# A change to a kernel

A Trainium2 kernel in raw Bass. Each change is traced through the code before it is run; then its result is given, and at the end why.

## The inputs

From the reference program:

~~~python
kernel_name = 'mk_cond_seq_d2_seqx_r2_309a82'
~~~

The reference program's inputs, by name, type and shape:

~~~text
x: float32 [128, 128, 512]
itok_B_0_7: int32 [128]
condB_theta: float32 [128]
condB_phi: float32 [128]
L0_cond_Wi: float32 [8, 512, 2048]
L0_cond_bi: float32 [8, 2048]
L0_cond_Wo: float32 [8, 2048, 512]
L0_cond_bo: float32 [8, 512]
L0_cond_gamma: float32 [8, 512]
L0_cond_beta: float32 [8, 512]
~~~

## The kernel

This version passes the check below.

~~~python
import concourse.bass as bass
from concourse import mybir
from contextlib import ExitStack
F32 = mybir.dt.float32
F16 = mybir.dt.float16
I32 = mybir.dt.int32
ALU = mybir.AluOpType
ACT = mybir.ActivationFunctionType
AX = mybir.AxisListType
ADD_LANES = bass.bass_isa.ReduceOp.add
P = 128
BANK = 512
LN_EPS = 1e-12
EXP1 = 1 << 23
EXP2 = 1 << 24
SCALE, INVERSE, BOUND = 204, 50, 65
SCALE_F, INVERSE_F = 268, -14
TWO_PI_PARTS = (6.28125, 0.0019350051879882812, 3.0199159819567e-07)
TO_INTEGER = 1.5 * 2.0 ** 23
BELOW_PI = 3.1415925
class Steps:
    def __init__(self, engine, sem):
        self.engine, self.sem, self.n = engine, sem, 0
    def step(self, ins):
        ins.then_inc(self.sem, 1)
        self.n += 1
        self.engine.wait_ge(self.sem, self.n)
    def clear(self):
        self.engine.sem_clear(self.sem)
        self.n = 0
def expert_mlp_rotate_kernel(nc, x, itok, theta, phi, Wi, bi, Wo, bo, gamma, beta, out):
    S, T, H = x.shape
    E, _, I = Wi.shape
    KH, KI = H // P, I // P
    NB = I // BANK
    GC = KI // NB
    Q = 4
    QN = H * I // P // Q
    XB = 4
    assert T == P and S == P and H == BANK and E % 2 == 0 and NB == Q == KH
    ctx = ExitStack()
    with ctx:
        def sb(name, shape, dt=F32):
            return ctx.enter_context(nc.sbuf_tensor(name, shape, dt))
        def pb(name, shape, dt=F32):
            return ctx.enter_context(nc.psum_tensor(name, shape, dt))
        def sem(name):
            return ctx.enter_context(nc.semaphore(name))
        wi16 = sb("wi16", [P, 2, 2, KH, I], F16)
        wo16 = sb("wo16", [P, 2, 2, KI, H], F16)
        staged = sb("staged", [P, 2, QN])
        bi_all = sb("bi_all", [P, 2, I])
        bgb_all = sb("bgb_all", [P, 2, 3, H])
        hid = sb("hid", [P, I])
        hT16 = sb("hT16", [P, 2, 2, GC, P], F16)
        xbuf = sb("xbuf", [P, XB, H])
        xs = sb("xs", [P, H])
        xT16 = sb("xT16", [P, 2, KH, P], F16)
        y = sb("y", [P, H])
        turned = sb("turned", [P, H])
        rot = sb("rot", [P, S, 8])
        ident = sb("ident", [P, P])
        tab = sb("tab", [1, 3 * S + 2 * E + 1], I32)
        BATCH, RANK, BUF, EXPERT, BEFORE = 0, S, 2 * S, 3 * S, 3 * S + E
        tok = sb("tok", [P, 6])
        SS, SX, SH, ZS, TM, TB = (tok[:, j:j + 1] for j in range(6))
        inv = sb("inv", [P, XB, 2])
        ISX, ISH = range(2)
        ex = sb("ex", [P, 2, 4])
        IWI, AWI, NBI, IWO = range(4)
        wscale = sb("wscale", [P, 2])
        ln = sb("ln", [P, 16])
        consts = sb("consts", [P, 6], I32)
        pool_s = sb("pool_s", [P, 4])
        boot_ss = sb("boot_ss", [P, 2 * Q + 3])
        z_ps = pb("z_ps", [P, NB, BANK])
        hT_ps = pb("hT_ps", [P, 2, BANK])
        xT_ps = pb("xT_ps", [P, BANK])
        o_ps = pb("o_ps", [P, BANK])
        keys_i = hid[:, 0:129].bitcast(I32)
        iota_i = hid[:, 132:261].bitcast(I32)
        keys_e = hid[:, 264:393]
        keys_k = hid[:, 396:525]
        iota_f = hid[:, 528:657]
        less = hid[:, 660:788]
        onehot = hid[:, 792:920]
        onehot_r = hid[:, 924:924 + E]
        after_r = hid[:, 940:940 + E + 1]
        ones = hid[:, 960:961]
        cols = hid[:, 964:980]
        angle = hid[:, 980:1010]
        spread = hid[:, 1024:1024 + 4 * P]
        s_idx = sem("s_idx")
        s_iota = sem("s_iota")
        s_ident = sem("s_ident")
        s_pool = sem("s_pool")
        s_dve = sem("s_dve")
        s_act = sem("s_act")
        s_ang = sem("s_ang")
        s_sin = sem("s_sin")
        s_less = sem("s_less")
        s_rankp = sem("s_rankp")
        s_onehot = sem("s_onehot")
        s_tabp = sem("s_tabp")
        s_tables = sem("s_tables")
        s_braw = [sem(f"s_braw{i}") for i in range(2 * Q)]
        s_bsq = sem("s_bsq")
        s_bsum = sem("s_bsum")
        s_bscale = sem("s_bscale")
        s_bhi = sem("s_bhi")
        s_bias = [sem(f"s_bias{i}") for i in range(2)]
        s_stage = [sem(f"s_stage{i}") for i in range(2)]
        s_unstage = [sem(f"s_unstage{i}") for i in range(2)]
        s_wi = sem("s_wi")
        s_wo = sem("s_wo")
        s_x = sem("s_x")
        s_y = sem("s_y")
        s_sq = sem("s_sq")
        s_sx = sem("s_sx")
        s_xs = sem("s_xs")
        s_xT = sem("s_xT")
        s_xhi = sem("s_xhi")
        s_xlo = sem("s_xlo")
        s_g1 = sem("s_g1")
        s_z = sem("s_z")
        s_gelu = sem("s_gelu")
        s_hs = sem("s_hs")
        s_hT = sem("s_hT")
        s_hhi = sem("s_hhi")
        s_hlo = sem("s_hlo")
        s_g2 = sem("s_g2")
        s_res = sem("s_res")
        s_done = sem("s_done")
        block = ctx.enter_context(nc.Block())
        def slot_value(engine, table, s, top):
            return engine.value_load(tab[0:1, bass.ds(s + table, 1)], min_val=0, max_val=top)
        def pipeline(engine, iteration):
            iteration(-1)
            iteration(0)
            iteration(1)
            with engine.Fori(2, S - 2) as s:
                iteration(s, True)
            for s in range(S - 2, S + 2):
                iteration(s)
        def there(s, d, inner):
            return inner or 0 <= s + d < S
        @block.sync
        def _(sp):
            sp.dma_start(keys_i[:, 0:S], itok.partition_broadcast(P)).then_inc(s_idx, 16)
            sp.dma_start(keys_i[:, S:S + 1], itok.rearrange("(p o) -> p o", o=1)).then_inc(s_idx, 16)
            sp.dma_start(angle[:, 0:1], theta.rearrange("(p o) -> p o", o=1)).then_inc(s_idx, 16)
            sp.dma_start(angle[:, 1:2], phi.rearrange("(p o) -> p o", o=1)).then_inc(s_idx, 16)
            def weight_quarter(m, e, q):
                if m == 0:
                    return Wi[bass.ds(e, 1), q * P:(q + 1) * P, :].rearrange("e p n -> p (e n)")
                rows = slice(q * GC * P, (q + 1) * GC * P)
                return Wo[bass.ds(e, 1), rows, :].rearrange("e (c p) n -> p (e c) n", p=P)
            def quarter_view(region, m):
                return region if m == 0 else region.rearrange("p (c n) -> p c n", n=H)
            def load_biases(e, b):
                sp.dma_start(bi_all[:, b, :], bi[bass.ds(e, 1), :].broadcast_to([P, I])).then_inc(s_bias[b], 16)
                for j, v in enumerate((bo, gamma, beta)):
                    sp.dma_start(bgb_all[:, b, j, :], v[bass.ds(e, 1), :].broadcast_to([P, H])).then_inc(s_bias[b], 16)
            sp.wait_ge(s_tables, 1)
            e0 = slot_value(sp, EXPERT, 0, E - 1)
            for m, w in enumerate((wi16, wo16)):
                raw = w[:, 1].rearrange("p a k n -> p (a k n)").bitcast(F32)
                for q in range(Q):
                    sp.dma_start(quarter_view(raw[:, q * QN:(q + 1) * QN], m),
                                 weight_quarter(m, e0, q)).then_inc(s_braw[m * Q + q], 16)
                if m == 0:
                    load_biases(e0, 0)
            def rank(r, b, nth):
                if not (isinstance(r, int) and r == 1):
                    sp.wait_ge(s_done, slot_value(sp, BEFORE, r - 1, S + 1))
                e = slot_value(sp, EXPERT, r, E - 1)
                load_biases(e, b)
                j = 0
                for m in range(2):
                    for again in range(2):
                        for q in range(Q):
                            used = (r - 1) * (2 * Q) + j // 2
                            if not isinstance(used, int) or used > 0:
                                sp.wait_ge(s_unstage[j % 2], used)
                            sp.dma_start(quarter_view(staged[:, j % 2, :], m),
                                         weight_quarter(m, e, q)).then_inc(s_stage[j % 2], 16)
                            j += 1
            rank(1, 1, 0)
            with sp.Fori(1, E // 2) as i:
                rank(i * 2, 0, i)
                rank(i * 2 + 1, 1, i)
        @block.gpsimd
        def _(pool):
            g = nc.gpsimd
            chain = Steps(pool, s_pool)
            g.iota(iota_i[:, 0:S], [[1, S]], base=0, channel_multiplier=0)
            g.iota(iota_i[:, S:S + 1], [[1, 1]], base=0, channel_multiplier=1)
            for j, c in enumerate((EXP2, EXP1, SCALE * EXP1, INVERSE * EXP1, (INVERSE + 30) * EXP1,
                                   BOUND * EXP1)):
                last = g.memset(consts[:, j:j + 1], c)
            last.then_inc(s_iota, 1)
            chain.step(g.memset(ident[:], 0.0))
            g.affine_select(out=ident[:], in_=ident[:], compare_op=ALU.not_equal, fill=1.0, base=0,
                            pattern=[[-1, P]], channel_multiplier=1).then_inc(s_ident, 1)
            def scale_of(ss, scale_out, outs, chain):
                c = consts
                chain.step(g.tensor_tensor(pool_s[:, 1:2].bitcast(I32), ss.bitcast(I32), c[:, 0:1], ALU.divide))
                chain.step(g.tensor_tensor(pool_s[:, 2:3].bitcast(I32), pool_s[:, 1:2].bitcast(I32), c[:, 1:2], ALU.mult))
                t = pool_s[:, 2:3].bitcast(I32)
                if scale_out is not None:
                    chain.step(g.tensor_tensor(scale_out.bitcast(I32), c[:, 2:3], t, ALU.subtract))
                for o, j in outs:
                    chain.step(g.tensor_tensor(o.bitcast(I32), t, c[:, j:j + 1], ALU.add))
            def scales(what, ss, b, chain):
                col = lambda k: ex[:, b, k:k + 1]
                if what == "wi":
                    scale_of(ss, wscale[:, 0:1], [(col(IWI), 3), (col(AWI), 4)], chain)
                elif what == "wo":
                    scale_of(ss, wscale[:, 1:2], [(col(IWO), 3)], chain)
                else:
                    scale_of(ss, None, [(col(NBI), 5)], chain)
            for n, what in enumerate(("wi", "bi", "wo")):
                pool.wait_ge(s_bsum, n + 1)
                ss = boot_ss[:, 2 * Q + n:2 * Q + n + 1]
                if what != "bi":
                    chain.step(g.partition_all_reduce(pool_s[:, 0:1], ss, P, ADD_LANES))
                    ss = pool_s[:, 0:1]
                scales(what, ss, 0, chain)
                g.engine_nop().then_inc(s_bscale, 1)
            PIECE = 1024
            def rank(r, b, nth):
                chain.clear()
                boot = isinstance(r, int) and r == 1
                before = None if boot else slot_value(pool, BEFORE, r - 1, S + 1)
                def quarter(j):
                    pool.wait_ge(s_stage[j % 2], 16)
                    pool.sem_clear(s_stage[j % 2])
                    return staged[:, j % 2, :]
                def fold(acc):
                    w = QN // 2
                    while w:
                        chain.step(g.tensor_tensor(acc[:, 0:w], acc[:, 0:w], acc[:, w:2 * w], ALU.add))
                        w //= 2
                    return acc[:, 0:1]
                j = 0
                for m, w in enumerate((wi16, wo16)):
                    hi = w[:, b, 0].rearrange("p k n -> p (k n)")
                    lo = w[:, b, 1].rearrange("p k n -> p (k n)")
                    room = lo.bitcast(F32)
                    acc, sq = room[:, 0:QN], room[:, QN:2 * QN]
                    for q in range(Q):
                        raw = quarter(j)
                        if j == 0 and boot:
                            pool.wait_ge(s_wo, 1)
                        elif j == 0:
                            pool.wait_ge(s_done, before)
                        for at in range(0, QN, PIECE):
                            p = slice(at, at + PIECE)
                            to = (acc if q == 0 else sq)[:, p]
                            ins = g.tensor_tensor(to, raw[:, p], raw[:, p], ALU.mult)
                            chain.step(ins)
                            if q:
                                chain.step(g.tensor_tensor(acc[:, p], acc[:, p], sq[:, p], ALU.add))
                        g.engine_nop().then_inc(s_unstage[j % 2], 1)
                        j += 1
                    fold(acc)
                    chain.step(g.partition_all_reduce(pool_s[:, 0:1], acc[:, 0:1], P, ADD_LANES))
                    scales(("wi", "wo")[m], pool_s[:, 0:1], b, chain)
                    if m == 0:
                        pool.wait_ge(s_bias[b], nth * 64 + 64)
                        chain.step(g.tensor_tensor(acc, bi_all[:, b, :], bi_all[:, b, :], ALU.mult))
                        fold(acc)
                        scales("bi", acc[:, 0:1], b, chain)
                    for q in range(Q):
                        raw = quarter(j)
                        for at in range(0, QN, PIECE):
                            p, o = slice(at, at + PIECE), slice(q * QN + at, q * QN + at + PIECE)
                            s = wscale[:, m:m + 1]
                            chain.step(g.tensor_scalar(hi[:, o], raw[:, p], s, 1.0, ALU.mult, ALU.mult))
                            chain.step(g.tensor_scalar(raw[:, p], raw[:, p], s, 1.0, ALU.mult, ALU.mult))
                            chain.step(g.tensor_tensor(lo[:, o], raw[:, p], hi[:, o], ALU.subtract))
                        g.engine_nop().then_inc(s_unstage[j % 2], 1)
                        j += 1
                    g.engine_nop().then_inc((s_wi, s_wo)[m], 1)
            rank(1, 1, 0)
            with pool.Fori(1, E // 2) as i:
                rank(i * 2, 0, i)
                rank(i * 2 + 1, 1, i)
        @block.scalar
        def _(act):
            a = nc.scalar
            chain = Steps(act, s_act)
            act.wait_ge(s_ang, 1)
            a.activation(angle[:, 20:24], angle[:, 16:20], ACT.Sin).then_inc(s_sin, 1)
            act.wait_ge(s_tables, 1)
            def load_x(s, b):
                act.dma_start(xbuf[:, bass.ds(s % XB, 1), :].rearrange("p a n -> p (a n)"),
                              x[bass.ds(b, 1), :, :].rearrange("a t n -> t (a n)")).then_inc(s_x, 16)
            def iteration(s, inner=False):
                if there(s, 2, inner):
                    b = slot_value(act, BATCH, s + 2, S - 1)
                if there(s, 1, inner):
                    act.wait_ge(s_x, (s + 2) * 16)
                    if inner or s >= 0:
                        act.wait_ge(s_xT, s + 1)
                if there(s, 2, inner):
                    if inner or s >= 2:
                        act.wait_ge(s_res, s - 1)
                    load_x(s + 2, b)
                if there(s, 1, inner):
                    xv = xbuf[:, bass.ds((s + 1) % XB, 1), :].rearrange("p a n -> p (a n)")
                    a.activation(xs[:], xv, ACT.Square, accum_out=SS).then_inc(s_sq, 1)
                    act.wait_ge(s_sx, 1)
                    act.sem_clear(s_sx)
                    a.activation(xs[:], xv, ACT.Copy, scale=SX).then_inc(s_xs, 1)
                def hi_group(n):
                    G = (s - 1) * NB + n
                    act.wait_ge(s_hT, G + 1)
                    if inner or G >= 2:
                        act.wait_ge(s_g2, G - 1)
                    a.activation(hT16[:, n % 2, 0].rearrange("p c t -> p (c t)"), hT_ps[:, n % 2, :],
                                 ACT.Copy).then_inc(s_hhi, 1)
                def gelu_bank(n):
                    hb = hid[:, n * BANK:(n + 1) * BANK]
                    act.wait_ge(s_z, s * NB + n + 1)
                    a.activation(hb, hb, ACT.Gelu).then_inc(s_gelu, 1)
                    act.wait_ge(s_gelu, s * NB + n + 1)
                    a.activation(hb, hb, ACT.Copy, scale=SH).then_inc(s_hs, 1)
                if there(s, -1, inner):
                    hi_group(0)
                    hi_group(1)
                if there(s, 1, inner):
                    act.wait_ge(s_xT, s + 2)
                    a.activation(xT16[:, 0].rearrange("p k t -> p (k t)"), xT_ps[:],
                                 ACT.Copy).then_inc(s_xhi, 1)
                if there(s, -2, inner):
                    b = slot_value(act, BATCH, s - 2, S - 1)
                    act.wait_ge(s_done, s)
                    act.dma_start(out[bass.ds(b, 1), :, :].rearrange("a t n -> t (a n)"),
                                  y[:]).then_inc(s_y, 16)
                if there(s, 0, inner):
                    gelu_bank(0)
                if there(s, -1, inner):
                    hi_group(2)
                if there(s, 0, inner):
                    gelu_bank(1)
                if there(s, -1, inner):
                    hi_group(3)
                if there(s, 0, inner):
                    gelu_bank(2)
                    gelu_bank(3)
            load_x(0, slot_value(act, BATCH, 0, S - 1))
            raws = [w[:, 1].rearrange("p a k n -> p (a k n)").bitcast(F32) for w in (wi16, wo16)]
            his = [w[:, 0, 0].rearrange("p k n -> p (k n)") for w in (wi16, wo16)]
            drop = z_ps[:].rearrange("p b n -> p (b n)")
            def squares(src, n):
                chain.step(a.activation(drop, src, ACT.Square, accum_out=boot_ss[:, n:n + 1]))
                a.nop().then_inc(s_bsq, 1)
            def hi_parts(m):
                act.wait_ge(s_bscale, (1, 3)[m])
                for q in range(Q):
                    c = slice(q * QN, (q + 1) * QN)
                    a.activation(his[m][:, c], raws[m][:, c], ACT.Copy,
                                 scale=wscale[:, m:m + 1]).then_inc(s_bhi, 1)
            for q in range(Q):
                act.wait_ge(s_braw[q], 16)
                squares(raws[0][:, q * QN:(q + 1) * QN], q)
            act.wait_ge(s_bias[0], 64)
            squares(bi_all[:, 0, :], 2 * Q + 1)
            hi_parts(0)
            for q in range(Q):
                act.wait_ge(s_braw[Q + q], 16)
                squares(raws[1][:, q * QN:(q + 1) * QN], Q + q)
            hi_parts(1)
            pipeline(act, iteration)
            act.wait_ge(s_y, 16 * S)
        @block.vector
        def _(dve):
            v = nc.vector
            chain = Steps(dve, s_dve)
            step = chain.step
            v.memset(ones, 1.0).then_inc(s_done, 1)
            dve.wait_ge(s_idx, 64)
            dve.wait_ge(s_iota, 1)
            turns, r = angle[:, 4:6], angle[:, 8:10]
            step(v.tensor_scalar(turns, angle[:, 0:2], 1.0 / 6.283185307179586, TO_INTEGER, ALU.mult, ALU.add))
            step(v.tensor_scalar(turns, turns, -TO_INTEGER, None, ALU.add))
            step(v.tensor_copy(r, angle[:, 0:2]))
            for part in TWO_PI_PARTS:
                step(v.scalar_tensor_tensor(out=r, in0=turns, scalar=-part, in1=r, op0=ALU.mult, op1=ALU.add))
            step(v.tensor_scalar(angle[:, 18:20], r, BELOW_PI, -BELOW_PI, ALU.min, ALU.max))
            step(v.scalar_tensor_tensor(out=r, in0=angle[:, 18:20], scalar=-1.0, in1=angle[:, 18:20],
                                        op0=ALU.mult, op1=ALU.max))
            v.tensor_scalar(angle[:, 16:18], r, -1.0, 1.5707963267948966, ALU.mult, ALU.add).then_inc(s_ang, 1)
            step(v.tensor_copy(keys_e, keys_i))
            step(v.tensor_copy(iota_f, iota_i))
            step(v.tensor_scalar(keys_k, keys_e, 0.0, float(E), ALU.is_lt, ALU.mult))
            step(v.tensor_tensor(keys_e, keys_e, keys_k, ALU.add))
            step(v.tensor_scalar(keys_e, keys_e, 0.0, E - 1.0, ALU.max, ALU.min))
            step(v.scalar_tensor_tensor(out=keys_k, in0=keys_e, scalar=float(S), in1=iota_f, op0=ALU.mult, op1=ALU.add))
            pos, start, first, rank, fe = (cols[:, j:j + 1] for j in range(5))
            e_col, k_col, i_col = keys_e[:, S:S + 1], keys_k[:, S:S + 1], iota_f[:, S:S + 1]
            step(v.tensor_scalar(less, keys_k[:, 0:S], k_col, None, ALU.is_lt))
            step(v.reduce_sum(pos, less, AX.X))
            step(v.tensor_scalar(less, keys_e[:, 0:S], e_col, None, ALU.is_lt))
            step(v.reduce_sum(start, less, AX.X))
            step(v.tensor_tensor(first, pos, start, ALU.is_equal))
            step(v.tensor_tensor(fe, first, e_col, ALU.mult))
            step(v.tensor_scalar(onehot, iota_f[:, 0:S], pos, None, ALU.is_equal))
            v.tensor_scalar(less, keys_e[:, 0:S], e_col, None, ALU.is_gt).then_inc(s_less, 1)
            dve.wait_ge(s_rankp, 1)
            step(v.tensor_copy(rank, xT_ps[:, 0:1]))
            step(v.tensor_scalar(onehot_r, iota_f[:, 0:E], rank, None, ALU.is_equal))
            step(v.tensor_scalar(after_r, iota_f[:, 0:E + 1], rank, None, ALU.is_gt))
            v.engine_nop().then_inc(s_onehot, 1)
            dve.wait_ge(s_tabp, 1)
            v.tensor_copy(tab[0:1, BATCH:BATCH + S], xT_ps[0:1, 0:S])
            v.tensor_copy(tab[0:1, RANK:RANK + S], xT_ps[0:1, S:2 * S])
            v.tensor_copy(tab[0:1, EXPERT:EXPERT + E], xT_ps[0:1, 2 * S:2 * S + E])
            step(v.tensor_scalar(tab[0:1, BEFORE:BEFORE + E + 1], xT_ps[0:1, 3 * S:3 * S + E + 1], 1.0, None, ALU.add))
            step(v.tensor_scalar(tab[0:1, BUF:BUF + S], tab[0:1, RANK:RANK + S], 1, None, ALU.bitwise_and))
            v.engine_nop().then_inc(s_tables, 1)
            dve.wait_ge(s_sin, 1)
            for j in range(4):
                step(v.tensor_copy(spread[:, j * P:(j + 1) * P], angle[:, 20 + j:21 + j].to_broadcast([P, P])))
            v.engine_nop().then_inc(s_onehot, 1)
            dve.wait_ge(s_tabp, 2)
            for col, src, sign in ((0, 0, 1), (1, 0, 1), (2, 1, 1), (3, 1, 1), (4, 2, -1), (5, 2, 1), (6, 3, -1), (7, 3, 1)):
                step(v.tensor_scalar(rot[:, :, col], o_ps[:, src * S:(src + 1) * S], float(sign), None, ALU.mult))
            def row(tile, b, cols=slice(None)):
                return tile[:, bass.ds(b, 1), cols].rearrange("p a n -> p (a n)")
            def as_int(ap):
                return ap.bitcast(I32)
            def scale_x(s, inner):
                dve.wait_ge(s_sq, s + 1)
                if inner or s >= 1:
                    dve.wait_ge(s_xs, s)
                step(v.tensor_scalar(as_int(TM), as_int(SS), 24, None, ALU.logical_shift_right))
                step(v.tensor_scalar(as_int(row(inv, s % XB, slice(ISX, ISX + 1))), as_int(TM),
                                     float(EXP1), float(INVERSE * EXP1), ALU.mult, ALU.add))
                v.tensor_scalar(as_int(SX), as_int(TM), float(-EXP1), float(SCALE * EXP1),
                                ALU.mult, ALU.add).then_inc(s_sx, 1)
            def scale_h(s, b, inner):
                if inner or s >= 1:
                    dve.wait_ge(s_hs, s * NB)
                isx = row(inv, s % XB, slice(ISX, ISX + 1))
                ish = row(inv, s % XB, slice(ISH, ISH + 1))
                of = lambda k: row(ex, b, slice(k, k + 1))
                step(v.tensor_scalar(TB, isx, of(AWI), of(NBI), ALU.mult, ALU.add))
                step(v.tensor_scalar(as_int(TM), as_int(TB), 23, None, ALU.logical_shift_right))
                step(v.tensor_scalar(as_int(SH), as_int(TM), float(-EXP1), float(SCALE_F * EXP1), ALU.mult, ALU.add))
                step(v.tensor_scalar(as_int(ish), as_int(TM), float(EXP1), float(INVERSE_F * EXP1), ALU.mult, ALU.add))
                step(v.tensor_tensor(ZS, isx, of(IWI), ALU.mult))
            def z_bank(s, n, b, inner):
                dve.wait_ge(s_g1, s * NB + n + 1)
                if inner or s >= 1:
                    dve.wait_ge(s_hT, (s - 1) * NB + n + 1)
                hb = slice(n * BANK, (n + 1) * BANK)
                v.scalar_tensor_tensor(out=hid[:, hb], in0=z_ps[:, n, :], scalar=ZS,
                                       in1=row(bi_all, b, hb), op0=ALU.mult, op1=ALU.add).then_inc(s_z, 1)
            def lo_group(s, n):
                dve.wait_ge(s_hhi, (s) * NB + n + 1)
                v.tensor_tensor(hT16[:, n % 2, 1].rearrange("p c t -> p (c t)"), hT_ps[:, n % 2, :],
                                hT16[:, n % 2, 0].rearrange("p c t -> p (c t)"), ALU.subtract).then_inc(s_hlo, 1)
            os, mean, var, t, rstd = ln[:, 0:1], ln[:, 1:2], ln[:, 2:3], ln[:, 3:4], ln[:, 4:5]
            def residual(s, b, inner):
                dve.wait_ge(s_g2, (s + 1) * NB)
                if inner or s >= 1:
                    dve.wait_ge(s_y, s * 16)
                step(v.tensor_tensor(os, row(inv, s % XB, slice(ISH, ISH + 1)), row(ex, b, slice(IWO, IWO + 1)), ALU.mult))
                v.scalar_tensor_tensor(out=y[:], in0=o_ps[:], scalar=os, in1=row(xbuf, s % XB), op0=ALU.mult, op1=ALU.add).then_inc(s_res, 1)
            def finish(s, b):
                bgb = lambda j: bgb_all[:, bass.ds(b, 1), j, :].rearrange("p a n -> p (a n)")
                dve.wait_ge(s_res, s + 1)
                step(v.tensor_tensor(y[:], y[:], bgb(0), ALU.add))
                step(v.bn_stats(ln[:, 8:14], y[:]))
                step(v.bn_aggr(ln[:, 1:3], ln[:, 8:14]))
                step(v.tensor_scalar(var, var, LN_EPS, None, ALU.add))
                step(v.tensor_scalar(as_int(t), as_int(var), 1, None, ALU.logical_shift_right))
                step(v.tensor_scalar(as_int(rstd), as_int(t), -1.0, float(0x5F3759DF), ALU.mult, ALU.add))
                for _ in range(3):
                    step(v.scalar_tensor_tensor(out=t, in0=rstd, scalar=var, in1=rstd, op0=ALU.mult, op1=ALU.mult))
                    step(v.tensor_scalar(t, t, -0.5, 1.5, ALU.mult, ALU.add))
                    step(v.tensor_tensor(rstd, rstd, t, ALU.mult))
                step(v.tensor_scalar(y[:], y[:], mean, rstd, ALU.subtract, ALU.mult))
                step(v.tensor_tensor(y[:], y[:], bgb(1), ALU.mult))
                step(v.tensor_tensor(y[:], y[:], bgb(2), ALU.add))
                quads = lambda ap: ap.rearrange("p (d f) -> p d f", f=4)
                table = lambda k: rot[:, bass.ds(s, 1), k:k + 4].to_broadcast([P, H // 4, 4])
                step(v.tensor_tensor(quads(turned[:]), quads(y[:]), table(4), ALU.mult))
                step(v.tensor_tensor(quads(y[:]), quads(y[:]), table(0), ALU.mult))
                pairs = lambda ap: ap.rearrange("p (d f) -> p d f", f=2)
                step(v.tensor_tensor(pairs(y[:])[:, :, 0], pairs(y[:])[:, :, 0], pairs(turned[:])[:, :, 1], ALU.add))
                v.tensor_tensor(pairs(y[:])[:, :, 1], pairs(y[:])[:, :, 1], pairs(turned[:])[:, :, 0], ALU.add).then_inc(s_done, 1)
            def iteration(s, inner=False):
                chain.clear()
                if there(s, -2, inner):
                    b2 = slot_value(dve, BUF, s - 2, 1)
                    residual(s - 2, b2, inner)
                if there(s, 1, inner):
                    scale_x(s + 1, inner)
                if there(s, -2, inner):
                    finish(s - 2, b2)
                if there(s, 0, inner):
                    b = slot_value(dve, BUF, s, 1)
                    dve.wait_ge(s_wi, slot_value(dve, RANK, s, E - 1) + 1)
                    scale_h(s, b, inner)
                if there(s, -1, inner):
                    lo_group(s - 1, 0)
                    lo_group(s - 1, 1)
                if there(s, 1, inner):
                    dve.wait_ge(s_xhi, s + 2)
                    v.tensor_tensor(xT16[:, 1].rearrange("p k t -> p (k t)"), xT_ps[:],
                                    xT16[:, 0].rearrange("p k t -> p (k t)"), ALU.subtract).then_inc(s_xlo, 1)
                if there(s, 0, inner):
                    z_bank(s, 0, b, inner)
                if there(s, -1, inner):
                    lo_group(s - 1, 2)
                if there(s, 0, inner):
                    z_bank(s, 1, b, inner)
                if there(s, -1, inner):
                    lo_group(s - 1, 3)
                if there(s, 0, inner):
                    z_bank(s, 2, b, inner)
                    z_bank(s, 3, b, inner)
            raws = [w[:, 1].rearrange("p a k n -> p (a k n)").bitcast(F32) for w in (wi16, wo16)]
            his = [w[:, 0, 0].rearrange("p k n -> p (k n)") for w in (wi16, wo16)]
            los = [w[:, 0, 1].rearrange("p k n -> p (k n)") for w in (wi16, wo16)]
            def total(m):
                step(v.reduce_sum(boot_ss[:, 2 * Q + 2 * m:2 * Q + 2 * m + 1], boot_ss[:, m * Q:(m + 1) * Q], AX.X))
                v.engine_nop().then_inc(s_bsum, 1)
            def lo_parts(m):
                for q in range(Q):
                    c = slice(q * QN, (q + 1) * QN)
                    dve.wait_ge(s_bhi, m * Q + q + 1)
                    step(v.scalar_tensor_tensor(out=los[m][:, c], in0=raws[m][:, c], scalar=wscale[:, m:m + 1],
                                                in1=his[m][:, c], op0=ALU.mult, op1=ALU.subtract))
                v.engine_nop().then_inc((s_wi, s_wo)[m], 1)
            dve.wait_ge(s_bsq, Q)
            total(0)
            dve.wait_ge(s_bsq, Q + 1)
            v.engine_nop().then_inc(s_bsum, 1)
            dve.wait_ge(s_bscale, 2)
            lo_parts(0)
            dve.wait_ge(s_bsq, 2 * Q + 1)
            total(1)
            dve.wait_ge(s_bscale, 3)
            lo_parts(1)
            pipeline(dve, iteration)
        @block.tensor
        def _(pe):
            t = nc.tensor
            fe, first, rank = cols[:, 4:5], cols[:, 2:3], cols[:, 3:4]
            pe.wait_ge(s_less, 1)
            t.matmul(xT_ps[:, 0:1], less, first, start=True, stop=True).then_inc(s_rankp, 1)
            pe.wait_ge(s_onehot, 1)
            t.matmul(xT_ps[0:1, 0:S], iota_f[:, S:S + 1], onehot, start=True, stop=True)
            t.matmul(xT_ps[0:1, S:2 * S], rank, onehot, start=True, stop=True)
            t.matmul(xT_ps[0:1, 2 * S:2 * S + E], fe, onehot_r, start=True, stop=True)
            t.matmul(xT_ps[0:1, 3 * S:3 * S + E + 1], ones, after_r, start=True, stop=True).then_inc(s_tabp, 1)
            pe.wait_ge(s_onehot, 2)
            for j in range(4):
                last = t.matmul(o_ps[:, j * S:(j + 1) * S], spread[:, j * P:(j + 1) * P], onehot, start=True, stop=True)
            last.then_inc(s_tabp, 1)
            pe.wait_ge(s_tables, 1)
            pe.wait_ge(s_ident, 1)
            PASSES = ((1, 0), (0, 1), (0, 0))
            def transpose_h(s, n, inner):
                G = s * NB + n
                pe.wait_ge(s_hs, G + 1)
                if inner or G >= 2:
                    pe.wait_ge(s_hlo, G - 1)
                for c in range(GC):
                    last = t.transpose(hT_ps[:, n % 2, c * P:(c + 1) * P],
                                       hid[:, (n * GC + c) * P:(n * GC + c + 1) * P], ident[:])
                last.then_inc(s_hT, 1)
            def first_product(s, n, b, inner):
                if inner or s >= 1:
                    pe.wait_ge(s_z, (s - 1) * NB + n + 1)
                cs = slice(n * BANK, (n + 1) * BANK)
                for k in range(KH):
                    for a, w in PASSES:
                        last = t.matmul(z_ps[:, n, :], xT16[:, a, k, :], wi16[:, bass.ds(b, 1), w, k, cs],
                                        start=(k == 0 and (a, w) == PASSES[0]),
                                        stop=(k == KH - 1 and (a, w) == PASSES[-1]))
                last.then_inc(s_g1, 1)
            def second_product(s, n, b):
                pe.wait_ge(s_hlo, s * NB + n + 1)
                for c in range(GC):
                    for a, w in PASSES:
                        last = t.matmul(o_ps[:], hT16[:, n % 2, a, c, :], wo16[:, bass.ds(b, 1), w, n * GC + c, :],
                                        start=(n == 0 and c == 0 and (a, w) == PASSES[0]),
                                        stop=(n == NB - 1 and c == GC - 1 and (a, w) == PASSES[-1]))
                last.then_inc(s_g2, 1)
            def iteration(s, inner=False):
                if there(s, 0, inner):
                    b = slot_value(pe, BUF, s, 1)
                    pe.wait_ge(s_wi, slot_value(pe, RANK, s, E - 1) + 1)
                    pe.wait_ge(s_xlo, s + 1)
                    for n in range(NB - 1):
                        first_product(s, n, b, inner)
                if there(s, -1, inner):
                    transpose_h(s - 1, 0, inner)
                if there(s, 0, inner):
                    first_product(s, NB - 1, b, inner)
                if there(s, -1, inner):
                    transpose_h(s - 1, 1, inner)
                if there(s, 1, inner):
                    pe.wait_ge(s_xs, s + 2)
                    for k in range(KH):
                        last = t.transpose(xT_ps[:, k * P:(k + 1) * P], xs[:, k * P:(k + 1) * P], ident[:])
                    last.then_inc(s_xT, 1)
                if there(s, -1, inner):
                    b1 = slot_value(pe, BUF, s - 1, 1)
                    pe.wait_ge(s_wo, slot_value(pe, RANK, s - 1, E - 1) + 1)
                    if inner or s >= 2:
                        pe.wait_ge(s_res, s - 1)
                    second_product(s - 1, 0, b1)
                    transpose_h(s - 1, 2, inner)
                    second_product(s - 1, 1, b1)
                    transpose_h(s - 1, 3, inner)
                    second_product(s - 1, 2, b1)
                    second_product(s - 1, 3, b1)
            pipeline(pe, iteration)
_INS = ["x", "itok_B_0_7", "condB_theta", "condB_phi", "L0_cond_Wi", "L0_cond_bi", "L0_cond_Wo",
        "L0_cond_bo", "L0_cond_gamma", "L0_cond_beta"]
def kernel(**inputs):
    import numpy as np
    import concourse.bacc as bacc
    from concourse import mybir as mb
    from concourse.bass_utils import run_bass_kernel_spmd
    nc = bacc.Bacc("TRN2", target_bir_lowering=False, num_devices=1)
    arrays, args = {}, []
    for name in _INS:
        a = np.ascontiguousarray(inputs[name])
        arrays[f"in_{name}"] = a
        args.append(nc.dram_tensor(f"in_{name}", a.shape, mb.dt.from_np(a.dtype), kind="ExternalInput").ap())
    shape = arrays["in_x"].shape
    args.append(nc.dram_tensor("out", shape, mb.dt.float32, kind="ExternalOutput").ap())
    expert_mlp_rotate_kernel(nc, *args)
    result = run_bass_kernel_spmd(nc, [arrays], core_ids=[0])
    return result.results[0]["out"]
~~~

## The check

Each version is built for the chip and then run in the instruction-level simulator with its race detector on. The run must end, and the outputs must be finite and agree with the reference within bounds. A version can fail by a data race, a semaphore race, a deadlock, NaN or inf, wrong values, a read of memory that it has not written, or a refusal by the build. The simulator fills memory that was never written with NaN and refuses most reads of bytes that still belong to an earlier tile.

## Change 1, to the kernel above

~~~diff
--- before.py
+++ after.py
@@ -36,7 +36,8 @@
     GC = KI // NB
     Q = 4
     QN = H * I // P // Q
-    XB = 4
+    XB = 8
+    RB = 3
     assert T == P and S == P and H == BANK and E % 2 == 0 and NB == Q == KH
     ctx = ExitStack()
     with ctx:
@@ -50,7 +51,7 @@
         wo16 = sb("wo16", [P, 2, 2, KI, H], F16)
         staged = sb("staged", [P, 2, QN])
         bi_all = sb("bi_all", [P, 2, I])
-        bgb_all = sb("bgb_all", [P, 2, 3, H])
+        bgb_all = sb("bgb_all", [P, RB, 3, H])
         hid = sb("hid", [P, I])
         hT16 = sb("hT16", [P, 2, 2, GC, P], F16)
         xbuf = sb("xbuf", [P, XB, H])
@@ -60,8 +61,8 @@
         turned = sb("turned", [P, H])
         rot = sb("rot", [P, S, 8])
         ident = sb("ident", [P, P])
-        tab = sb("tab", [1, 3 * S + 2 * E + 1], I32)
-        BATCH, RANK, BUF, EXPERT, BEFORE = 0, S, 2 * S, 3 * S, 3 * S + E
+        tab = sb("tab", [1, 4 * S + 2 * E + 1], I32)
+        BATCH, RANK, BUF, BUF3, EXPERT, BEFORE = 0, S, 2 * S, 3 * S, 4 * S, 4 * S + E
         tok = sb("tok", [P, 6])
         SS, SX, SH, ZS, TM, TB = (tok[:, j:j + 1] for j in range(6))
         inv = sb("inv", [P, XB, 2])
@@ -130,10 +131,11 @@
         s_hlo = sem("s_hlo")
         s_g2 = sem("s_g2")
         s_res = sem("s_res")
+        s_ln = sem("s_ln")
         s_done = sem("s_done")
         block = ctx.enter_context(nc.Block())
-        def slot_value(engine, table, s, top):
-            return engine.value_load(tab[0:1, bass.ds(s + table, 1)], min_val=0, max_val=top)
+        def slot_value(engine, table, s, top, least=0):
+            return engine.value_load(tab[0:1, bass.ds(s + table, 1)], min_val=least, max_val=top)
         def pipeline(engine, iteration):
             iteration(-1)
             iteration(0)
@@ -157,10 +159,10 @@
                 return Wo[bass.ds(e, 1), rows, :].rearrange("e (c p) n -> p (e c) n", p=P)
             def quarter_view(region, m):
                 return region if m == 0 else region.rearrange("p (c n) -> p c n", n=H)
-            def load_biases(e, b):
+            def load_biases(e, b, b3):
                 sp.dma_start(bi_all[:, b, :], bi[bass.ds(e, 1), :].broadcast_to([P, I])).then_inc(s_bias[b], 16)
                 for j, v in enumerate((bo, gamma, beta)):
-                    sp.dma_start(bgb_all[:, b, j, :], v[bass.ds(e, 1), :].broadcast_to([P, H])).then_inc(s_bias[b], 16)
+                    sp.dma_start(bgb_all[:, b3, j, :], v[bass.ds(e, 1), :].broadcast_to([P, H])).then_inc(s_bias[b], 16)
             sp.wait_ge(s_tables, 1)
             e0 = slot_value(sp, EXPERT, 0, E - 1)
             for m, w in enumerate((wi16, wo16)):
@@ -169,12 +171,14 @@
                     sp.dma_start(quarter_view(raw[:, q * QN:(q + 1) * QN], m),
                                  weight_quarter(m, e0, q)).then_inc(s_braw[m * Q + q], 16)
                 if m == 0:
-                    load_biases(e0, 0)
+                    load_biases(e0, 0, 0)
             def rank(r, b, nth):
-                if not (isinstance(r, int) and r == 1):
-                    sp.wait_ge(s_done, slot_value(sp, BEFORE, r - 1, S + 1))
                 e = slot_value(sp, EXPERT, r, E - 1)
-                load_biases(e, b)
+                if isinstance(r, int) and r == 1:
+                    load_biases(e, b, r)
+                else:
+                    sp.wait_ge(s_res, slot_value(sp, BEFORE, r - 1, S, 1))
+                    load_biases(e, b, bass.ds(r % RB, 1))
                 j = 0
                 for m in range(2):
                     for again in range(2):
@@ -231,7 +235,7 @@
             def rank(r, b, nth):
                 chain.clear()
                 boot = isinstance(r, int) and r == 1
-                before = None if boot else slot_value(pool, BEFORE, r - 1, S + 1)
+                before = None if boot else slot_value(pool, BEFORE, r - 1, S, 1)
                 def quarter(j):
                     pool.wait_ge(s_stage[j % 2], 16)
                     pool.sem_clear(s_stage[j % 2])
@@ -253,7 +257,7 @@
                         if j == 0 and boot:
                             pool.wait_ge(s_wo, 1)
                         elif j == 0:
-                            pool.wait_ge(s_done, before)
+                            pool.wait_ge(s_res, before)
                         for at in range(0, QN, PIECE):
                             p = slice(at, at + PIECE)
                             to = (acc if q == 0 else sq)[:, p]
@@ -304,8 +308,8 @@
                     if inner or s >= 0:
                         act.wait_ge(s_xT, s + 1)
                 if there(s, 2, inner):
-                    if inner or s >= 2:
-                        act.wait_ge(s_res, s - 1)
+                    if inner or s >= 3:
+                        act.wait_ge(s_ln, s - 1)
                     load_x(s + 2, b)
                 if there(s, 1, inner):
                     xv = xbuf[:, bass.ds((s + 1) % XB, 1), :].rearrange("p a n -> p (a n)")
@@ -326,29 +330,32 @@
                     a.activation(hb, hb, ACT.Gelu).then_inc(s_gelu, 1)
                     act.wait_ge(s_gelu, s * NB + n + 1)
                     a.activation(hb, hb, ACT.Copy, scale=SH).then_inc(s_hs, 1)
-                if there(s, -1, inner):
+                back, here = there(s, -1, inner), there(s, 0, inner)
+                if back:
                     hi_group(0)
+                if here:
+                    gelu_bank(0)
+                if back:
                     hi_group(1)
                 if there(s, 1, inner):
                     act.wait_ge(s_xT, s + 2)
                     a.activation(xT16[:, 0].rearrange("p k t -> p (k t)"), xT_ps[:],
                                  ACT.Copy).then_inc(s_xhi, 1)
+                if here:
+                    gelu_bank(1)
+                if back:
+                    hi_group(2)
+                if here:
+                    gelu_bank(2)
+                if back:
+                    hi_group(3)
+                if here:
+                    gelu_bank(3)
                 if there(s, -2, inner):
                     b = slot_value(act, BATCH, s - 2, S - 1)
-                    act.wait_ge(s_done, s)
+                    act.wait_ge(s_done, s - 1)
                     act.dma_start(out[bass.ds(b, 1), :, :].rearrange("a t n -> t (a n)"),
                                   y[:]).then_inc(s_y, 16)
-                if there(s, 0, inner):
-                    gelu_bank(0)
-                if there(s, -1, inner):
-                    hi_group(2)
-                if there(s, 0, inner):
-                    gelu_bank(1)
-                if there(s, -1, inner):
-                    hi_group(3)
-                if there(s, 0, inner):
-                    gelu_bank(2)
-                    gelu_bank(3)
             load_x(0, slot_value(act, BATCH, 0, S - 1))
             raws = [w[:, 1].rearrange("p a k n -> p (a k n)").bitcast(F32) for w in (wi16, wo16)]
             his = [w[:, 0, 0].rearrange("p k n -> p (k n)") for w in (wi16, wo16)]
@@ -379,7 +386,7 @@
             v = nc.vector
             chain = Steps(dve, s_dve)
             step = chain.step
-            v.memset(ones, 1.0).then_inc(s_done, 1)
+            step(v.memset(ones, 1.0))
             dve.wait_ge(s_idx, 64)
             dve.wait_ge(s_iota, 1)
             turns, r = angle[:, 4:6], angle[:, 8:10]
@@ -417,7 +424,13 @@
             v.tensor_copy(tab[0:1, BATCH:BATCH + S], xT_ps[0:1, 0:S])
             v.tensor_copy(tab[0:1, RANK:RANK + S], xT_ps[0:1, S:2 * S])
             v.tensor_copy(tab[0:1, EXPERT:EXPERT + E], xT_ps[0:1, 2 * S:2 * S + E])
-            step(v.tensor_scalar(tab[0:1, BEFORE:BEFORE + E + 1], xT_ps[0:1, 3 * S:3 * S + E + 1], 1.0, None, ALU.add))
+            v.tensor_copy(tab[0:1, BEFORE:BEFORE + E + 1], xT_ps[0:1, 3 * S:3 * S + E + 1])
+            wrapped, reached = keys_e[0:1, 0:S], keys_k[0:1, 0:S]
+            step(v.tensor_copy(wrapped, xT_ps[0:1, S:2 * S]))
+            for m in range(RB, E, RB):
+                step(v.tensor_scalar(reached, xT_ps[0:1, S:2 * S], float(m), -float(RB), ALU.is_ge, ALU.mult))
+                step(v.tensor_tensor(wrapped, wrapped, reached, ALU.add))
+            step(v.tensor_copy(tab[0:1, BUF3:BUF3 + S], wrapped))
             step(v.tensor_scalar(tab[0:1, BUF:BUF + S], tab[0:1, RANK:RANK + S], 1, None, ALU.bitwise_and))
             v.engine_nop().then_inc(s_tables, 1)
             dve.wait_ge(s_sin, 1)
@@ -463,17 +476,19 @@
                 v.tensor_tensor(hT16[:, n % 2, 1].rearrange("p c t -> p (c t)"), hT_ps[:, n % 2, :],
                                 hT16[:, n % 2, 0].rearrange("p c t -> p (c t)"), ALU.subtract).then_inc(s_hlo, 1)
             os, mean, var, t, rstd = ln[:, 0:1], ln[:, 1:2], ln[:, 2:3], ln[:, 3:4], ln[:, 4:5]
-            def residual(s, b, inner):
+            def residual(s, inner):
+                b = slot_value(dve, BUF, s, 1)
                 dve.wait_ge(s_g2, (s + 1) * NB)
-                if inner or s >= 1:
-                    dve.wait_ge(s_y, s * 16)
                 step(v.tensor_tensor(os, row(inv, s % XB, slice(ISH, ISH + 1)), row(ex, b, slice(IWO, IWO + 1)), ALU.mult))
-                v.scalar_tensor_tensor(out=y[:], in0=o_ps[:], scalar=os, in1=row(xbuf, s % XB), op0=ALU.mult, op1=ALU.add).then_inc(s_res, 1)
-            def finish(s, b):
-                bgb = lambda j: bgb_all[:, bass.ds(b, 1), j, :].rearrange("p a n -> p (a n)")
+                xr = row(xbuf, s % XB)
+                v.scalar_tensor_tensor(out=xr, in0=o_ps[:], scalar=os, in1=xr, op0=ALU.mult, op1=ALU.add).then_inc(s_res, 1)
+            def normalise(s):
+                b3 = slot_value(dve, BUF3, s, RB - 1)
+                bgb = lambda j: bgb_all[:, bass.ds(b3, 1), j, :].rearrange("p a n -> p (a n)")
+                xr = row(xbuf, s % XB)
                 dve.wait_ge(s_res, s + 1)
-                step(v.tensor_tensor(y[:], y[:], bgb(0), ALU.add))
-                step(v.bn_stats(ln[:, 8:14], y[:]))
+                step(v.tensor_tensor(xr, xr, bgb(0), ALU.add))
+                step(v.bn_stats(ln[:, 8:14], xr))
                 step(v.bn_aggr(ln[:, 1:3], ln[:, 8:14]))
                 step(v.tensor_scalar(var, var, LN_EPS, None, ALU.add))
                 step(v.tensor_scalar(as_int(t), as_int(var), 1, None, ALU.logical_shift_right))
@@ -482,46 +497,56 @@
                     step(v.scalar_tensor_tensor(out=t, in0=rstd, scalar=var, in1=rstd, op0=ALU.mult, op1=ALU.mult))
                     step(v.tensor_scalar(t, t, -0.5, 1.5, ALU.mult, ALU.add))
                     step(v.tensor_tensor(rstd, rstd, t, ALU.mult))
-                step(v.tensor_scalar(y[:], y[:], mean, rstd, ALU.subtract, ALU.mult))
-                step(v.tensor_tensor(y[:], y[:], bgb(1), ALU.mult))
-                step(v.tensor_tensor(y[:], y[:], bgb(2), ALU.add))
+                step(v.tensor_scalar(xr, xr, mean, rstd, ALU.subtract, ALU.mult))
+                step(v.tensor_tensor(xr, xr, bgb(1), ALU.mult))
+                v.tensor_tensor(xr, xr, bgb(2), ALU.add).then_inc(s_ln, 1)
+            def rotate(s, inner):
                 quads = lambda ap: ap.rearrange("p (d f) -> p d f", f=4)
                 table = lambda k: rot[:, bass.ds(s, 1), k:k + 4].to_broadcast([P, H // 4, 4])
-                step(v.tensor_tensor(quads(turned[:]), quads(y[:]), table(4), ALU.mult))
-                step(v.tensor_tensor(quads(y[:]), quads(y[:]), table(0), ALU.mult))
                 pairs = lambda ap: ap.rearrange("p (d f) -> p d f", f=2)
+                xr = row(xbuf, s % XB)
+                dve.wait_ge(s_ln, s + 1)
+                step(v.tensor_tensor(quads(turned[:]), quads(xr), table(4), ALU.mult))
+                if inner or s >= 1:
+                    dve.wait_ge(s_y, s * 16)
+                step(v.tensor_tensor(quads(y[:]), quads(xr), table(0), ALU.mult))
                 step(v.tensor_tensor(pairs(y[:])[:, :, 0], pairs(y[:])[:, :, 0], pairs(turned[:])[:, :, 1], ALU.add))
                 v.tensor_tensor(pairs(y[:])[:, :, 1], pairs(y[:])[:, :, 1], pairs(turned[:])[:, :, 0], ALU.add).then_inc(s_done, 1)
             def iteration(s, inner=False):
                 chain.clear()
-                if there(s, -2, inner):
-                    b2 = slot_value(dve, BUF, s - 2, 1)
-                    residual(s - 2, b2, inner)
-                if there(s, 1, inner):
-                    scale_x(s + 1, inner)
-                if there(s, -2, inner):
-                    finish(s - 2, b2)
-                if there(s, 0, inner):
+                ahead, here = there(s, 1, inner), there(s, 0, inner)
+                back, last = there(s, -1, inner), there(s, -2, inner)
+                if last:
+                    residual(s - 2, inner)
+                if here:
                     b = slot_value(dve, BUF, s, 1)
                     dve.wait_ge(s_wi, slot_value(dve, RANK, s, E - 1) + 1)
                     scale_h(s, b, inner)
-                if there(s, -1, inner):
+                if ahead:
+                    scale_x(s + 1, inner)
+                if last:
+                    normalise(s - 2)
+                if back:
                     lo_group(s - 1, 0)
+                if here:
+                    z_bank(s, 0, b, inner)
+                if back:
                     lo_group(s - 1, 1)
-                if there(s, 1, inner):
+                if ahead:
                     dve.wait_ge(s_xhi, s + 2)
                     v.tensor_tensor(xT16[:, 1].rearrange("p k t -> p (k t)"), xT_ps[:],
                                     xT16[:, 0].rearrange("p k t -> p (k t)"), ALU.subtract).then_inc(s_xlo, 1)
-                if there(s, 0, inner):
-                    z_bank(s, 0, b, inner)
-                if there(s, -1, inner):
+                if here:
+                    z_bank(s, 1, b, inner)
+                if last:
+                    rotate(s - 2, inner)
+                if back:
                     lo_group(s - 1, 2)
-                if there(s, 0, inner):
-                    z_bank(s, 1, b, inner)
-                if there(s, -1, inner):
+                if here:
+                    z_bank(s, 2, b, inner)
+                if back:
                     lo_group(s - 1, 3)
-                if there(s, 0, inner):
-                    z_bank(s, 2, b, inner)
+                if here:
                     z_bank(s, 3, b, inner)
             raws = [w[:, 1].rearrange("p a k n -> p (a k n)").bitcast(F32) for w in (wi16, wo16)]
             his = [w[:, 0, 0].rearrange("p k n -> p (k n)") for w in (wi16, wo16)]
@@ -629,7 +654,8 @@
     import concourse.bacc as bacc
     from concourse import mybir as mb
     from concourse.bass_utils import run_bass_kernel_spmd
-    nc = bacc.Bacc("TRN2", target_bir_lowering=False, num_devices=1)
+    nc = bacc.Bacc("TRN2", target_bir_lowering=False, num_devices=1,
+                   dynamic_dma_scratch_size=1024)
     arrays, args = {}, []
     for name in _INS:
         a = np.ascontiguousarray(inputs[name])
~~~

### Trace

1. Hunks in order.
- `XB` 4→8 and `RB = 3`; `bgb_all` gains a third slot, and `xbuf` and `inv` get 8 slots.
- `tab` gains `BUF3`, so the `EXPERT` and `BEFORE` offsets move.
- New semaphore `s_ln`; `slot_value` gains `least`.
- SP: `load_biases` takes `b3`; the rank wait moves from `s_done` to `s_res`. Pool: the same move.
- ACT: the wait ahead of `load_x` becomes `s_ln` ≥ `s - 1`, under `inner or s >= 3`. The gelu and hi groups are interleaved differently, and the output DMA goes last with `s_done` ≥ `s - 1`.
- DVE: the `ones` memset becomes a step and no longer increments `s_done`. `BEFORE` loses its +1, and `BUF3` is built. `finish` splits into `normalise` (on `xbuf`, increments `s_ln`) and `rotate` (increments `s_done`). The iteration is reordered.
- Builder: `dynamic_dma_scratch_size=1024`.

2. Space. The asserts give H = 512, KH = 4, I = 2048, KI = 16, QN = 2048. Bytes per partition: `wi16` 65536, `wo16` 65536, `staged` 16384, `bi_all` 16384, `bgb_all` 18432, `hid` 8192, `hT16` 4096, `xbuf` 16384, `xs` 2048, `xT16` 2048, `y` 2048, `turned` 2048, `rot` 4096, `ident` 512. These sum to 223744. `tab` is 2052 + 8E, and the small tensors are about 276. With E = 8 the total is about 226136. The Trainium skill's SBUF page gives 224 KiB active (229376) less the DMA scratch. Read as bytes per partition, a scratch of 1024 leaves 228352, so about 2.2 KB is free. With 16 KiB reserved it would not fit, which explains the builder argument. Pool issues no DMA here, so the small scratch serves no printed user.

3. `s_done` counts. The memset's increment is gone, and token t's `rotate` brings the count to t+1. ACT needs token s-2, and waits for `s - 1`. This agrees.

4. Rank reuse. `BEFORE[k]` sums `iota > rank`, so it counts tokens with rank below k. Rank r waits for `s_res` ≥ `BEFORE[r-1]`, the tokens of rank ≤ r-2. Their `bi_all`, `wi16`, `wo16` and `ex` reads precede their `s_res` increment. At r = 2 the value is at least 1, as `least=1` states.
Slot r%3 of `bgb_all` was read by `normalise` for rank r-3. A residual of rank r-2 comes at least one DVE iteration later, after `rotate` waited on `s_ln`, so that read is over. If two or more trailing ranks are empty, the load of rank D+2 (D distinct experts) could meet `normalise(127)`. That depends on the drawn indices, which are not printed.

5. Operand forms. `bgb_all[:, b3, j, :]` with `bass.ds(r % RB, 1)` keeps a dimension of 1, [P,1,H], against a source of [P,H]. Other dynamic slices in the kernel are flattened by `rearrange`. Whether `dma_start` accepts this shape pair, and whether `% 3` lowers on a loop value, is decided outside the printed lines; both stay open.

6. `BUF3`. `wrapped` and `reached` use row 0 of `keys_e` and `keys_k`. The `less` and `onehot` instructions that read those keys finish earlier: `onehot` is a step, and the last `less` signals PE before `s_rankp` returns. For E = 8, m = 3 and 6 subtract 3 each, so rank 7 gives 1. The step-waited writes precede `s_tables`.

7. `xbuf` reuse. `load_x(s+2)` overwrites the slot of token s-6. `rotate(s-6)` ran in DVE iteration s-4, and `s_ln` ≥ s-1 comes from iteration s. The data are safe. The remaining question is whether that wait can be met where it stands.

8. Who increments `s_ln`: only `v.tensor_tensor(xr, xr, bgb(2), ALU.add).then_inc(s_ln, 1)` in `normalise`. Token t brings it to t+1, so `s - 1` needs `normalise(s-2)`, which DVE runs in its own iteration s.
DVE order in iteration s: `residual(s - 2, inner)`, `scale_h`, `scale_x(s + 1, inner)`, then `normalise(s - 2)`. Inside `scale_x(s+1)` stands `dve.wait_ge(s_sq, s + 1)` with its own s, so it waits for s+2: the Square of token s+1.
ACT order in iteration s: wait `s_x`, wait `s_xT`, wait `s_ln` ≥ s-1, `load_x(s + 2, b)`, then `a.activation(xs[:], xv, ACT.Square, accum_out=SS).then_inc(s_sq, 1)` for token s+1.

9. First trips by hand.
- s = -1: ACT squares token 0, `s_sq` = 1; DVE `scale_x(0)` needs 1.
- s = 0: token 1, `s_sq` = 2; no `s_ln` wait, since s < 3 and not inner.
- s = 1: token 2, `s_sq` = 3; again no `s_ln` wait. DVE needs 3 and passes. There is no `normalise` yet, since `there(1, -2)` is false.
- s = 2 is the first trip of `engine.Fori(2, S - 2)`, with `inner` True. The guard `inner or s >= 3` holds, so ACT waits for `s_ln` ≥ 1. `s_ln` is 0.
- DVE at s = 2: `residual(0)` needs `s_g2` ≥ 4, which PE's iteration 1 supplies. `scale_h(2)` needs `s_hs` ≥ 8, from ACT's iteration 1. `scale_x(3)` then waits for `s_sq` ≥ 4 while `s_sq` is 3.

10. Can anything else break this? The fourth `s_sq` increment is ACT's Square of token 3, behind the `s_ln` wait in ACT's own program. The first `s_ln` increment is DVE's `normalise(0)`, behind the `s_sq` wait in DVE's program. Each wait blocks its own instruction stream, and no other engine increments either semaphore. The old wait on `s_res` was satisfied by `residual(s-2)`, which precedes `scale_x`; the new one names a later event. The cycle does not depend on timing or inputs.

11. Other waits in the reordered body. ACT's `gelu_bank(0)` after `hi_group(0)` needs `s_z`, and DVE gives `z_bank(s, 0)` after `lo_group(s-1, 0)`. PE transposes bank 1 of token s-1 without needing later gelu work. No second cycle appears there, though ACT does not reach these lines at s = 2.

12. Weighing. The shape and modulus forms of step 5 could stop the build first, but nothing printed shows a refusal. The empty-rank race needs particular inputs and lies far later in the run. The ACT–DVE cycle is certain on every schedule, at the first inner trip. The forecast is a hang with ACT waiting for `s_ln` ≥ 1 and DVE waiting for `s_sq` ≥ 4.

Verdict before the run: it deadlocks (chance of passing: 3 in 100).

### Result

The version deadlocked.

~~~text
DeadlockException: Deadlock detected!
simulate(): machine quiescent with 13 timeline(s) still parked — deadlock:
  Core 0: DVE waits for ACT, ACT waits for DVE.
  The program has branches, so an instruction said to be still to come may never run.
  Core 0: DVE is stuck at I-2353 (RegisterAlu, just before kernel.py:451): s_sq (Sem135) is 3 and must be >= 4. ACT I-1653 (Activation, kernel.py:316) would add 1, but comes 3 instructions after I-6038, where ACT is stuck; 1 more instruction would add to it.
  Core 0: ACT is stuck at I-6038 (FusedRegOps, just before kernel.py:301): s_ln (Sem150) is 0 and must be >= 1. DVE I-2430 (TensorTensor, kernel.py:502) would add 1, but comes 29 instructions after I-2353, where DVE is stuck; 4 more instructions would add to it.
  Core 0: PE is stuck at I-4265 (Matmult, kernel.py:636): s_xs (Sem137) is 3 and must be >= 4. ACT I-1656 (Activation, kernel.py:319) would add 1, but comes 5 instructions after I-6038, where ACT is stuck; 1 more instruction would add to it.
  Core 0: PL is stuck at I-810 (ISA, kernel.py:241): s_stage0 (Sem127) is 0 and must be >= 16. SP I-248 (DMACopy, kernel.py:189) would add 16, but comes 10 i
~~~

## Trying a fix

Steps 8 to 10 found it: DVE at `s_sq` 3, needing 4, and ACT at `s_ln` 0, needing 1, block each other at s = 2. PE's `s_xs` wait follows; the message is cut afterwards. `load_x` must wait for an earlier normalisation; `s - 2` matches the guard `s >= 3`.

~~~diff
--- before.py
+++ after.py
@@ -310,5 +310,5 @@
                 if there(s, 2, inner):
                     if inner or s >= 3:
-                        act.wait_ge(s_ln, s - 1)
+                        act.wait_ge(s_ln, s - 2)
                     load_x(s + 2, b)
                 if there(s, 1, inner):
~~~

The wait now names `normalise(s - 3)`, in DVE's previous iteration, whose `scale_x(s)` needs only ACT's previous Square. With eight slots, `load_x(s + 2)` replaces token s-6, whose `rotate` reads finished before that normalisation. At s = 2 the count is zero, as other inner waits already allow. Space is unchanged. Traced onward, the reordered waits close no second cycle. Empty trailing ranks could still expose the `bgb_all` race of step 4, but that needs particular indices. Chance of passing: 90 in 100.

The patched version passed the check.

The run confirms that the patch cures the deadlock; the patched version was not run on a chip. The whole change stays. `s_ln` ≥ s-2 is still stricter than the slot needs: `normalise(s - 5)` already follows `rotate(s - 6)`. "`scale_x(s)` needs only ACT's previous Square" is false: it also waits for `s_xs` ≥ s, met in ACT's iteration s-2. SP's `s_res` wait before `load_biases` could be mended for empty ranks.

## Why change 1 failed

The deciding rule comes from the code: each engine follows its own stream, and the next increment that each of the two waits needs lies behind the other wait. The Trainium skill's overview page says that engines synchronize only through semaphores, so a chip would hang too. In the passing kernel the same place waited on `s_res`, which `residual(s - 2, ...)` incremented before `scale_x`.

The trace in hindsight. Steps 8 to 10 decided it.

Step 4 is false in "If two or more trailing ranks are empty": rank D+2 exists in the load only if ranks D, D+1 and D+2 are all empty, so three are needed. The patched version keeps those lines; whether its inputs reach that case is not printed.

Step 2 took the scratch size "as bytes per partition", a guess. Step 5 left the `bgb_all` shape and `% RB` open; the failing and the patched version were both built, which settles that the builder accepts them. Its "Other dynamic slices in the kernel are flattened by `rearrange`" is false as a general statement: `wi16[:, bass.ds(b, 1), w, k, cs]` goes into a matmul unflattened, and `rot[:, bass.ds(s, 1), k:k + 4]` is only broadcast.

Step 6 is false in naming `onehot` among the instructions "that read those keys": it reads `iota_f` and `pos`. The last readers of those columns are the `less` instructions, which do finish earlier, so its conclusion stands.

To carry over. When a slot-reuse wait is moved to a later event in a software-pipelined loop, check whether that event itself needs, directly or through other engines, work that stands behind the moved wait. A guard such as `inner or s >= 3` does not exempt the first loop trip.
